# A change to a kernel

A Trainium2 kernel in raw Bass. Each change is traced through the code before it is run; then its result is given, and at the end why.

## The inputs

From the reference program:

~~~python
kernel_name = 'mk_decoder_postln_d1_seqx_r4_eae3f8'
~~~

The reference program's inputs, by name, type and shape:

~~~text
x: float32 [64, 128, 256]
ctx_768: float32 [64, 128, 192]
L0_attn_time_decay: float32 [256]
L0_attn_time_first: float32 [256]
L0_attn_Wk: float32 [256, 256]
L0_attn_Wv: float32 [256, 256]
L0_attn_Wr: float32 [256, 256]
L0_attn_Wo: float32 [256, 256]
L0_attn_ln_gamma: float32 [256]
L0_attn_ln_beta: float32 [256]
L0_xattn_Wq: float32 [256, 512]
L0_xattn_Wk: float32 [192, 512]
L0_xattn_Wv: float32 [192, 512]
L0_xattn_Wout: float32 [512, 256]
L0_xattn_bout: float32 [256]
L0_ffn_group_centroids: float32 [8, 256]
L0_ffn_expert_centroids: float32 [32, 256]
L0_ffn_bias: float32 [32]
L0_ffn_wg: float32 [32, 256, 512]
L0_ffn_wu: float32 [32, 256, 512]
L0_ffn_wd: float32 [32, 512, 256]
L0_ffn_sg: float32 [256, 512]
L0_ffn_su: float32 [256, 512]
L0_ffn_sd: float32 [512, 256]
~~~

## The kernel

This version passes the check below. Parts that the changes do not touch are left out, as marked.

~~~python
from contextlib import ExitStack
import concourse.bass as bass
from concourse import mybir
F32 = mybir.dt.float32
F32R = mybir.dt.float32r
I32 = mybir.dt.int32
U32 = mybir.dt.uint32
ALU = mybir.AluOpType
ACT = mybir.ActivationFunctionType
AX = mybir.AxisListType
P = 128
B, T, D = 64, 128, 256
TG = 4
NG = B // TG
GW = TG * T
GX = TG * D
DC = D // P
# ... lines 18 to 22 left out
HC = HID // P
E, G, K = 32, 8, 4
# ... lines 25 to 37 stand in the diff
def rows(x, g, j=0, n=TG):
    return x[:, bass.ds(g * GX + j * D, n * D)]
def grouped(ap, n=TG):
    return ap.rearrange("p (t d) -> p t d", t=n)
def apart(eng, past):
    eng.sem_inc(past, 1)
ONE = 1
DMA = 16
def begin(eng, *counts, dma=()):
    for c in counts:
        eng.sem_inc(c, ONE)
    for c in dma:
        eng.sem_inc(c, DMA)
class Parts:
    def __init__(self, nc, ctx, tag):
        self.nc, self.ctx, self.tag = nc, ctx, tag
    def sb(self, name, shape, dt=F32):
        return self.ctx.enter_context(self.nc.sbuf_tensor(self.tag + name, shape, dt))
    def bank(self, name):
        return self.ctx.enter_context(self.nc.psum_tensor(self.tag + name, [P, 512], F32))
    def sem(self, name):
        return self.ctx.enter_context(self.nc.semaphore(self.tag + name))
def setup_stage(nc, k, dram):
    with ExitStack() as ctx:
        p = Parts(nc, ctx, "c_")
        td, tf = p.sb("td", [P, DC]), p.sb("tf", [P, DC])
        zero, ones = p.sb("zero", [P, T]), p.sb("ones", [P, T])
# ... lines 65 to 71 left out
        iot, squared = p.sem("iot"), p.sem("squared")
        with nc.Block() as block:
# ... lines 74 to 84 left out
            def _(pool):
# ... lines 86 to 92 left out
                pool.affine_select(out=k.ident[:], in_=k.ident[:], compare_op=ALU.not_equal, fill=1.0, base=0,
                                   pattern=[[-1, P]], channel_multiplier=1).then_inc(ident, 1)
                pool.affine_select(out=k.before[:], in_=k.before[:], compare_op=ALU.is_gt, fill=0.0, base=0,
                                   pattern=[[1, P]], channel_multiplier=-1).then_inc(tri, 1)
                first = k.keep[:].rearrange("p (b t) -> p b t", b=TG)[:, :, 0:1]
# ... lines 98 to 104 stand in the diff
            def _(act):
# ... lines 106 to 109 left out
            def _(dve):
                dve.memset(zero[:], 0.0).then_inc(table, 1)
# ... lines 112 to 149 left out
        run, y = p.sb("run", [P, DC, GW]), p.sb("y", [P, DC, GW])
# ... lines 151 to 158 left out
        w_in, x_in = p.sem("w_in"), p.sem("x_in")
        stat_rdy, mv_rdy, ve_rdy, rs_rdy, off_rdy = (p.sem(n) for n in ("stat", "mv", "ve", "rs", "off"))
        xn_rdy, t_done, xnt_rdy = p.sem("xn"), p.sem("t_done"), p.sem("xnt")
# ... lines 162 to 165 left out
        def at_least(g, n):
            return not isinstance(g, int) or g >= n
# ... lines 168 to 286 left out
                def rstd(g, mv_s, used, ve_s, rs_s, off_s, mv_t, ve_t, nm_t, rs_t, off_t):
                    if at_least(g, 1):
                        pool.wait_ge(used, ONE + g)
                    pool.wait_ge(mv_s, ONE + g + 1)
                    apart(pool, k.past_pool)
                    pool.tensor_scalar(ve_t[:], mv_t[:, :, 1], EPS, None, ALU.add).then_inc(ve_s, 1)
                    pool.tensor_scalar(nm_t[:], mv_t[:, :, 0], -1.0, None, ALU.mult).then_inc(ve_s, 1)
                    pool.wait_ge(ve_s, ONE + 2 * (g + 1))
                    pool.tensor_tensor(rs_t[:], ve_t[:], k.mhalf[:], ALU.pow).then_inc(rs_s, 1)
                    pool.wait_ge(rs_s, ONE + g + 1)
                    pool.tensor_tensor(off_t[:], nm_t[:], rs_t[:], ALU.mult).then_inc(off_s, 1)
# ... lines 298 to 385 left out
class Plan:
    def __init__(self, k, p):
# ... lines 388 to 404 stand in the diff
            ins.then_inc(self.step, 1)
            dve.wait_ge(self.step, done[0])
# ... lines 407 to 409 left out
        for s in range(1, NSET):
            then(dve.tensor_scalar(more[:], taken[:], float(s * SETW), None, ALU.is_gt))
            then(dve.tensor_tensor(n_items[:], n_items[:], more[:], ALU.add))
# ... lines 413 to 434 stand in the diff
        sp.wait_ge(self.plan_in, 32)
def attention_stage(nc, k, dram):
    with ExitStack() as ctx:
# ... lines 438 to 440 left out
        xs, xt = p.sb("xs", [P, TG, D]), p.sb("xt", [P, DC, GW])
# ... lines 442 to 455 left out
        zero = p.sb("zero", [P, D])
# ... lines 457 to 464 left out
        dif, ex = p.sb("dif", [P, TG, K]), p.sb("ex", [P, TG, K])
        esum, er = p.sb("esum", [P, TG]), p.sb("er", [P, TG])
        hot, hit = p.sb("hot", [P, TG, K, E]), p.sb("hit", [P, TG, K, E])
        mask, sofar = p.sb("mask", [P, TG, E]), p.sb("sofar", [P, TG, E])
# ... lines 469 to 478 stand in the diff
        bank_v, bank_o = p.bank("v"), p.bank("o")
        w_in, wo_in = p.sem("w_in"), p.sem("wo_in")
        c_in = [p.sem(f"c_in{i}") for i in range(2)]
        a_done, a_out = ([p.sem(f"{n}{i}") for i in range(2)] for n in ("a_done", "a_out"))
        s_done, nb_rdy, e_rdy = p.sem("s_done"), p.sem("nb"), p.sem("e")
        rden_rdy, n_rdy, t_done, t_out = p.sem("rden"), p.sem("n"), p.sem("t_done"), p.sem("t_out")
        v_done, ot_rdy, o_done, h_rdy = p.sem("v_done"), p.sem("ot"), p.sem("o_done"), p.sem("h")
        xb_rdy, stat_rdy, mv_rdy, ve_rdy = p.sem("xb"), p.sem("stat"), p.sem("mv"), p.sem("ve")
        rs_rdy, x2_rdy, x2_out, xs_rdy = p.sem("rs"), p.sem("x2"), p.sem("x2_out"), p.sem("xs")
        rxs_rdy, nms_rdy, nrm_rdy, ex_rdy = p.sem("rxs"), p.sem("nms"), p.sem("nrm"), p.sem("ex")
        step, mask_rdy, slot_rdy, dif_rdy = p.sem("step"), p.sem("mask"), p.sem("slot"), p.sem("dif")
        scattered, tok_rdy = p.sem("scattered"), p.sem("tok")
        COUNTED = K + TG
        blank_rdy, blanked, half_rdy = p.sem("blank_rdy"), p.sem("blanked"), p.sem("half_rdy")
        INVERTED, GROUPED, CHOSEN, STEPS = 2, 11, 15, 23
        plan = Plan(k, p)
# ... lines 495 to 505 left out
        def whole(h):
# ... lines 507 to 512 left out
        def upto(h, kind, m):
# ... lines 514 to 517 left out
        def groups(eng, slot):
            for b in range(TG):
                slot(0, 0, b)
            def two(i):
                for par in (1, 0):
                    g = 2 * i + (1 if par else 2)
                    for b in range(TG):
                        slot(g, par, b)
            two(0)
            with eng.Fori(1, (NG - 2) // 2) as i:
                two(i)
            for b in range(TG):
                slot(NG - 1, 1, b)
# ... lines 531 to 534 left out
        with nc.Block() as block:
            @block.sync
            def _(sp):
                begin(sp, dma=(w_in, wo_in, *c_in, x2_out, filled, blanked))
                sp.dma_start(wq[:], dram["wq"].rearrange("(c p) n -> p c n", p=P)).then_inc(w_in, 16)
                sp.dma_start(wk[:], dram["wxk"].rearrange("(c p) n -> p c n", p=CC)).then_inc(w_in, 16)
                sp.dma_start(ct[0][:], ctx_d[:, :, 0:GW]).then_inc(c_in[0], 16)
                sp.dma_start(wv[:], dram["wxv"].rearrange("(c p) n -> p c n", p=CC)).then_inc(w_in, 16)
# ... lines 543 to 560 stand in the diff
                        for n in range(2):
                            sp.wait_ge(a_done[n], ONE + before(g + 1, n))
                            apart(sp, k.past_sp)
                        sp.dma_start(ct[par][:], ctx_d[:, :, bass.ds((g + 2) * GW, GW)]).then_inc(c_in[par], 16)
# ... lines 565 to 567 left out
                with sp.Fori(2, (NG - 2) // 2) as i:
                    turnover(i)
# ... lines 570 to 578 stand in the diff
                def fill(g, par, b, f):
                    for kind, m, i in jobs(g, b, f):
                        out = bank_a[i]
                        pe.wait_ge(a_out[i], ONE + before(g, i) + upto(g, kind, m) - 1)
# ... lines 583 to 716 left out
                def normed(g):
                    act.wait_ge(nms_rdy, ONE + g + 1)
                    for j in range(TG):
                        last = act.activation(rows(k.x, g, j, 1), rows(k.x, g, j, 1), ACT.Identity,
                                              bias=off[:, j:j + 1], scale=rs[:, j:j + 1])
                    last.then_inc(x2_rdy, 1)
# ... lines 723 to 746 left out
            def _(pool):
                pool.memset(zero[:], 0.0).then_inc(zero_rdy, 1)
                begin(pool, xs_rdy, xb_rdy, ve_rdy, rs_rdy, rxs_rdy, nms_rdy, nrm_rdy, tok_rdy, mask_rdy)
# ... lines 750 to 757 stand in the diff
                def stage(g):
                    pool.tensor_copy(xs[:], grouped(rows(k.x, g))).then_inc(xs_rdy, 1)
                    pool.tensor_tensor(grouped(rows(k.x, g)), grouped(rows(k.x, g)),
                                       k.bout[:, None, :].to_broadcast([P, TG, D]), ALU.add).then_inc(xb_rdy, 1)
                def rstd(g, first=False):
                    pool.wait_ge(mv_rdy, ONE + g + 1)
                    apart(pool, k.past_pool)
                    pool.tensor_scalar(ve[:], mv[:, :, 1], EPS, None, ALU.add).then_inc(ve_rdy, 1)
                    pool.tensor_scalar(nms[:], mv[:, :, 0], -1.0, None, ALU.mult).then_inc(ve_rdy, 1)
                    pool.tensor_scalar(dvar[:], mv[:, :, 1], float(D), None, ALU.mult).then_inc(ve_rdy, 1)
                    pool.wait_ge(ve_rdy, ONE + 3 * (g + 1))
                    if not first:
                        pool.wait_ge(x2_rdy, ONE + g)
                    pool.tensor_tensor(rs[:], ve[:], k.mhalf[:], ALU.pow).then_inc(rs_rdy, 1)
                    pool.wait_ge(rs_rdy, ONE + g + 1)
                    pool.tensor_tensor(off[:], nms[:], rs[:], ALU.mult).then_inc(nms_rdy, 1)
# ... lines 774 to 787 left out
                def counted(r):
# ... lines 789 to 801 left out
                    apart(pool, k.past_pool)
                def scatter(r, batches, paced):
                    for j in batches:
# ... lines 805 to 812 stand in the diff
                            pool.wait_ge(t_done, ONE + 2 * (TG * (r + 3) + 2))
                        apart(pool, k.past_pool)
# ... lines 815 to 827 stand in the diff
                        for i in range(2):
                            pool.wait_ge(a_done[i], ONE + before(g + 1, i) + upto(g + 1, "t", i))
                        apart(pool, k.past_pool)
# ... lines 831 to 858 left out
            def _(dve):
# ... lines 860 to 917 left out
                def place(r):
                    then = Steps(r, CHOSEN)
                    h = r + 3
                    dve.wait_ge(a_out[0], ONE + before(h, 0) + upto(h, "rp", 0))
                    then(dve.tensor_scalar(base[:], esel[:], float(ES), None, ALU.mult))
                    dve.wait_ge(ex_rdy, ONE + r + 1)
# ... lines 924 to 930 stand in the diff
                    then(dve.tensor_tensor(far[:], far[:], pos[:], ALU.add))
                    dve.tensor_tensor(slot_i[:], far[:], base[:], ALU.add).then_inc(slot_rdy, 1)
                    assert then.done == STEPS, then.done
# ... lines 934 to 1019 left out
def split_product(pe, out, chunks):
    last = None
    for n, ((lh, ll), (rh, rl)) in enumerate(chunks):
        for t, (a, b) in enumerate(((lh, rh), (lh, rl), (ll, rh))):
            last = pe.matmul(out, a, b, start=(n == 0 and t == 0), stop=(n == len(chunks) - 1 and t == 2))
    return last
def expert_stage(nc, k, dram):
    with ExitStack() as ctx:
        p = Parts(nc, ctx, "e_")
        raw_g = [p.sb(f"raw_g{i}", [P, DC, HID]) for i in range(2)]
        raw_u = [p.sb(f"raw_u{i}", [P, DC, HID]) for i in range(2)]
        raw_d = [p.sb(f"raw_d{i}", [P, HC, D]) for i in range(2)]
# ... lines 1032 to 1039 stand in the diff
        hid = [p.sb(f"hid{i}", [P, SETW]) for i in range(2)]
        ht = [[p.sb(f"ht{i}{h}", [P, HC, SETW], F32R) for h in "hl"] for i in range(2)]
        out = [p.sb(f"out{i}", [RT, TI, D]) for i in range(2)]
        bank_t = [p.bank(f"t{i}") for i in range(2)]
        bank_g = [p.bank(f"g{i}") for i in range(2)]
        bank_u = [p.bank(f"u{i}") for i in range(2)]
# ... lines 1046 to 1052 stand in the diff
        wh_rdy, wl_rdy, out_rdy = p.sem("wh"), p.sem("wl"), p.sem("out")
# ... lines 1054 to 1060 stand in the diff
        PIECES = [(raw_g, wg, 0), (raw_g, wg, 1), (raw_u, wu, 0), (raw_u, wu, 1)]
        assert len(PIECES) == HC == 4 and DC == 2
        def at_least(w, n):
            return not isinstance(w, int) or w >= n
        def items_of(eng):
            return eng.value_load(k.plan[0:1, 2:3], min_val=1, max_val=E * NSET)
        def rounds(eng, first, again):
# ... lines 1068 to 1072 left out
            more = eng.value_load(k.plan[0:1, 3:4], min_val=0, max_val=E * NSET - 1) // 2
            return more + 1, more * 2 + 1
        with nc.Block() as block:
            @block.sync
            def _(sp):
# ... lines 1078 to 1099 left out
                def load_down(w, a):
                    e = expert(w)
# ... lines 1102 to 1130 stand in the diff
                                          (dest_in[a], used)):
                        sp.wait_ge(landed, DMA + 16 * times)
                        apart(sp, k.past_sp)
            @block.gpsimd
            def _(pool):
# ... lines 1136 to 1145 left out
                def down_low(w, par):
                    if at_least(w, 2):
                        pool.wait_ge(d_done, ONE + NP * (w - 1))
                    for m in range(HC):
# ... lines 1150 to 1169 stand in the diff
                    gather(1, 1, 0)
                    item(0, 0, 0)
                    item(1, 1, 0)
                def again(i):
# ... lines 1174 to 1189 stand in the diff
                def turn(w, a, i):
                    pe.wait_ge(x_in[a], 16 * TI * (i + 1))
# ... lines 1192 to 1198 left out
                def up(w, a):
                    pe.wait_ge(xl_rdy, ONE + DC * (w + 1))
                    pe.wait_ge(wl_rdy, ONE + HC * (w + 1))
                    for m in range(HC):
                        job = HC * w + m
                        for wt, bank, used, done in ((wg, bank_g, sg_rdy, g_done), (wu, bank_u, hid_rdy, u_done)):
                            if at_least(job, 2):
                                pe.wait_ge(used, ONE + job - 1)
# ... lines 1207 to 1210 left out
                def down(w, a):
# ... lines 1212 to 1222 stand in the diff
                def first():
# ... lines 1224 to 1236 left out
                used, last = rounds(pe, first, again)
                down(last, 1)
            @block.scalar
            def _(act):
# ... lines 1241 to 1265 left out
                def item(w, a, i):
                    for m in range(HC):
                        job = HC * w + m
                        act.wait_ge(g_done, ONE + job + 1)
                        if at_least(job, 2):
                            act.wait_ge(hid_rdy, ONE + job - 1)
                        act.activation(sg[m % 2][:], bank_g[m % 2][:, 0:SETW], ACT.Silu).then_inc(sg_rdy, 1)
                        weights_high(w + 1, 1 - a, i + a, m)
                        if m:
                            hidden_high(w, a, m - 1)
                    hidden_high(w, a, HC - 1)
                    turned(w + 1)
                    down_high(w, a, i)
# ... lines 1279 to 1284 left out
                def again(i):
                    item(2 * i, 0, i)
                    item(2 * i + 1, 1, i)
                rounds(act, first, again)
# ... lines 1289 to 1295 stand in the diff
                    dve.tensor_tensor(parts[par][1][:, c, :], raw[par][:, c, :], parts[par][0][:, c, :].bitcast(F32),
                                      ALU.subtract).then_inc(wl_rdy, 1)
# ... lines 1298 to 1306 left out
                def item(w, a):
                    for m in range(HC):
                        job = HC * w + m
                        dve.wait_ge(sg_rdy, ONE + job + 1)
                        dve.wait_ge(u_done, ONE + job + 1)
                        if at_least(job, 2):
                            dve.wait_ge(hl_rdy, ONE + job - 1)
                        dve.tensor_tensor(hid[m % 2][:], sg[m % 2][:], bank_u[m % 2][:, 0:SETW], ALU.mult)\
                           .then_inc(hid_rdy, 1)
                        weights_low(w + 1, 1 - a, m)
                        if m:
                            hidden_low(w, a, m - 1)
                    hidden_low(w, a, HC - 1)
                    turned(w + 1)
                def gated(w, a, i):
                    dve.wait_ge(dest_in[a], DMA + 16 * (i + 1))
                    gate = dest[a][:].bitcast(F32)
# ... lines 1324 to 1331 stand in the diff
                    turned(0)
                    item(0, 0)
# ... lines 1334 to 1340 left out
                used, last = rounds(dve, first, again)
                gated(last, 1, used - 1)
def combine_stage(nc, k, dram):
    with ExitStack() as ctx:
        p = Parts(nc, ctx, "f_")
# ... lines 1346 to 1351 stand in the diff
        stat, mv = p.sb("stat", [P, TG, 6]), p.sb("mv", [P, TG, 2])
        ve, rs = p.sb("ve", [P, TG]), p.sb("rs", [P, TG])
        bank_t = [p.bank(f"t{i}") for i in range(2)]
        bank_g = [p.bank(f"g{i}") for i in range(2)]
# ... lines 1356 to 1369 stand in the diff
            group(0, 0, 0)
            group(1, 1, 0)
            with eng.Fori(1, NG // 2 - 1) as i:
                group(2 * i, 0, i)
                group(2 * i + 1, 1, i)
            group(NG - 2, 0, NG // 2 - 1)
            group(NG - 1, 1, NG // 2 - 1)
        def is_last(g):
            return isinstance(g, int) and g == NG - 1
# ... lines 1379 to 1423 stand in the diff
                def turn(g, a, i):
                    pe.wait_ge(xs_in[a], DMA + 16 * (i + 1))
# ... lines 1426 to 1453 left out
                def group(g, a, i):
                    up(g)
                    if not is_last(g):
                        turn(g + 1, 1 - a, i + a)
                    if at_least(g, 1):
                        down(g - 1, 1 - a)
# ... lines 1460 to 1464 left out
            def _(act):
# ... lines 1466 to 1476 left out
                def group(g, a, i):
                    for m in range(HC):
                        job = HC * g + m
                        act.wait_ge(g_done, ONE + job + 1)
                        if at_least(job, 2):
                            act.wait_ge(hid_rdy, ONE + job - 1)
                        act.activation(sg[m % 2][:], bank_g[m % 2][:], ACT.Silu).then_inc(sg_rdy, 1)
                        if m:
                            hidden_high(g, a, m - 1)
                    hidden_high(g, a, HC - 1)
                    if not is_last(g):
                        turned(g + 1)
# ... lines 1489 to 1494 left out
            def _(dve):
# ... lines 1496 to 1501 left out
                def hidden_low(g, a, m):
                    dve.wait_ge(hh_rdy, ONE + HC * g + m + 1)
# ... lines 1504 to 1510 stand in the diff
                        dve.wait_ge(d_done, ONE + 2 * g + h + 1)
                        dve.tensor_tensor(res[a][:, 2 * h:2 * h + 2, :],
                                          bank_d[h][:].rearrange("p (t d) -> p t d", t=2),
                                          acc[a][:, 2 * h:2 * h + 2, :], ALU.add).then_inc(sum_rdy, 1)
                def moments(g, a):
                    dve.wait_ge(sum_rdy, ONE + 2 * (g + 1))
# ... lines 1517 to 1526 left out
                def normed(g, a):
                    dve.wait_ge(rs_rdy, ONE + g + 1)
                    for j in range(TG):
                        last = dve.tensor_scalar(res[a][:, j, :], res[a][:, j, :], mv[:, j, 0:1], rs[:, j:j + 1],
                                                 ALU.subtract, ALU.mult)
                    last.then_inc(res_rdy, 1)
                def group(g, a, i):
                    for m in range(HC):
                        job = HC * g + m
                        dve.wait_ge(sg_rdy, ONE + job + 1)
                        dve.wait_ge(u_done, ONE + job + 1)
                        if at_least(job, 2):
                            dve.wait_ge(hl_rdy, ONE + job - 1)
                        dve.tensor_tensor(hid[m % 2][:], sg[m % 2][:], bank_u[m % 2][:], ALU.mult).then_inc(hid_rdy, 1)
                        if m:
# ... lines 1542 to 1554 stand in the diff
                       .then_inc(xl_rdy, 1)
                for i, w in enumerate((wg, wu, wd)):
                    dve.wait_ge(wh_rdy, i + 1)
                    dve.tensor_tensor(w[1][:], raw[i][:], w[0][:].bitcast(F32), ALU.subtract).then_inc(wl_rdy, 1)
# ... lines 1559 to 1566 left out
def build(nc, dram):
    with ExitStack() as ctx:
        def sb(name, shape, dt=F32):
            return ctx.enter_context(nc.sbuf_tensor(name, shape, dt))
        k = Kept()
        k.ident, k.before, k.ones = sb("ident", [P, P]), sb("before", [P, P]), sb("ones", [P, P])
        k.mhalf = sb("mhalf", [P, TG])
        k.td, k.tf, k.gam, k.bet = (sb(n, [P, DC]) for n in ("td", "tf", "gam", "bet"))
        k.decay, k.keep = sb("decay", [P, DC, T]), sb("keep", [P, GW])
# ... lines 1576 to 1588 stand in the diff
            attention_stage(nc, k, dram)
# ... lines 1590 to 1614 left out
~~~

## The check

Each version is built for the chip and then run in the instruction-level simulator with its race detector on. The run must end, and the outputs must be finite and agree with the reference within bounds. A version can fail by a data race, a semaphore race, a deadlock, NaN or inf, wrong values, a read of memory that it has not written, or a refusal by the build. The simulator fills memory that was never written with NaN and refuses most reads of bytes that still belong to an earlier tile. The race detector takes semaphore waits and drains, with what follows from them, as order. Queue order serves between TensorE's matmuls and transposes, except in the row-tile case below; on another engine it does not order a compute instruction's write after an earlier compute instruction's read, whatever the distance. It also counts as data races, when nothing orders them, two engines on one PSUM bank and 32-partition quadrant, reads included; two matmuls from different row tiles of one tiling mode into one bank and quadrant; and two Pool instructions in which different Q7 cores both read or both write the same 16 partitions, the cores being counted from each operand's start partition. A wait on an engine's compute instruction covers its earlier compute instructions. Most reads of SBUF or PSUM bytes last written under another tensor's name are refused, padding included.

## Change 1, to the kernel above

~~~diff
--- before.py
+++ after.py
@@ -25,13 +25,13 @@
 EG = E // G
 NTOP = G // 2
 CAP = int(B * T / E * K * 1.25)
-TI, RT = 4, 112
+TI, RT = 2, 128
 SETW = TI * RT
 NSET = -(-CAP // SETW)
 ES = NSET * SETW
+PARTS = -(-(E * NSET + 3) // P)
 SLOTS = E * ES
 FAR = 4 * SLOTS
-BLANKS = max(n for n in range(1, P + 1) if (E * NSET + 1) % n == 0)
 EPS = 1e-5
 SCALE = DH ** -0.5
 NEG = 1e9
@@ -98,7 +98,6 @@
                 pool.memset(first, 0.0).then_inc(tri, 1)
                 pool.iota(k.iota_e[:], pattern=[[1, E]], base=0, channel_multiplier=0,
                           allow_small_or_imprecise_dtypes=True).then_inc(iot, 1)
-                pool.iota(k.tok[:], pattern=[[T, TG]], base=0, channel_multiplier=1).then_inc(iot, 1)
                 pool.wait_ge(cent, 1)
                 pool.tensor_tensor(nrm[:, 1:2], nrm[:, 0:1], half[0:G + E, :], ALU.pow).then_inc(root, 1)
             @block.scalar
@@ -388,17 +387,18 @@
         self.k = k
         self.taken, self.n_items, self.more = (p.sb(n, [P, E]) for n in ("taken", "n_items", "more"))
         self.ones, self.upto, self.whole = (p.sb(n, [P, E]) for n in ("p_ones", "upto", "whole"))
-        self.item, self.col, self.col_i = p.sb("item", [P, 1]), p.sb("col", [P, 4]), p.sb("col_i", [P, 4], I32)
+        self.item, self.col = p.sb("item", [P, PARTS]), p.sb("col", [P, PARTS, 4])
+        self.col_i = p.sb("col_i", [P, PARTS, 4], I32)
         self.item_rdy, self.total, self.step, self.listed, self.plan_in = \
             (p.sem(n) for n in ("item_rdy", "total", "plan_step", "listed", "plan_in"))
     def totals(self, pe, bank):
         pe.matmul(bank[:, 0:E], self.k.ones[:], self.k.count[:], start=True, stop=True).then_inc(self.total, 1)
     def numbers(self, pool):
-        pool.iota(self.item[:], pattern=[[0, 1]], base=0, channel_multiplier=1,
+        pool.iota(self.item[:], pattern=[[P, PARTS]], base=0, channel_multiplier=1,
                   allow_small_or_imprecise_dtypes=True).then_inc(self.item_rdy, 1)
     def make(self, dve, bank):
         taken, n_items, more, ones = self.taken, self.n_items, self.more, self.ones
-        upto, whole, item, col, col_i = self.upto, self.whole, self.item, self.col, self.col_i
+        upto, whole, item = self.upto, self.whole, self.item
         done = [0]
         def then(ins):
             done[0] += 1
@@ -413,22 +413,24 @@
         then(dve.memset(ones[:], 1.0))
         then(dve.tensor_tensor_scan(upto[:], ones[:], n_items[:], 0.0, ALU.mult, ALU.add))
         dve.wait_ge(self.item_rdy, 1)
-        then(dve.tensor_scalar(whole[:], upto[:], item[:, 0:1], None, ALU.is_le))
-        then(dve.tensor_reduce(col[:, 0:1], whole[:], AX.X, ALU.add))
-        then(dve.tensor_tensor(more[:], n_items[:], whole[:], ALU.mult))
-        then(dve.tensor_reduce(col[:, 1:2], more[:], AX.X, ALU.add))
-        then(dve.tensor_tensor(col[:, 2:3], item[:], col[:, 1:2], ALU.subtract))
-        then(dve.tensor_scalar(col[:, 2:3], col[:, 2:3], float(SETW), None, ALU.mult))
-        then(dve.tensor_scalar(col[:, 3:4], col[:, 0:1], float(ES), None, ALU.mult))
-        then(dve.tensor_tensor(col[:, 3:4], col[:, 3:4], col[:, 2:3], ALU.add))
-        then(dve.tensor_scalar(col_i[:, 0:1], col[:, 3:4], float(SLOTS), None, ALU.min))
-        then(dve.tensor_scalar(col_i[:, 1:2], col[:, 0:1], float(E - 1), None, ALU.min))
-        then(dve.tensor_copy(col_i[:, 2:3], upto[:, E - 1:E]))
-        dve.tensor_scalar(col_i[:, 3:4], upto[:, E - 1:E], -1.0, None, ALU.add).then_inc(self.listed, 1)
+        for part in range(PARTS):
+            col, col_i = self.col[:, part, :], self.col_i[:, part, :]
+            then(dve.tensor_scalar(whole[:], upto[:], item[:, part:part + 1], None, ALU.is_le))
+            then(dve.tensor_reduce(col[:, 0:1], whole[:], AX.X, ALU.add))
+            then(dve.tensor_tensor(more[:], n_items[:], whole[:], ALU.mult))
+            then(dve.tensor_reduce(col[:, 1:2], more[:], AX.X, ALU.add))
+            then(dve.tensor_tensor(col[:, 2:3], item[:, part:part + 1], col[:, 1:2], ALU.subtract))
+            then(dve.tensor_scalar(col[:, 2:3], col[:, 2:3], float(SETW), None, ALU.mult))
+            then(dve.tensor_scalar(col[:, 3:4], col[:, 0:1], float(ES), None, ALU.mult))
+            then(dve.tensor_tensor(col[:, 3:4], col[:, 3:4], col[:, 2:3], ALU.add))
+            then(dve.tensor_scalar(col_i[:, 0:1], col[:, 3:4], float(SLOTS), None, ALU.min))
+            then(dve.tensor_scalar(col_i[:, 1:2], col[:, 0:1], float(E - 1), None, ALU.min))
+            then(dve.tensor_copy(col_i[:, 2:3], upto[:, E - 1:E]))
+            dve.tensor_scalar(col_i[:, 3:4], upto[:, E - 1:E], -1.0, None, ALU.add).then_inc(self.listed, 1)
     def deliver(self, sp):
         k = self.k
-        sp.wait_ge(self.listed, 1)
-        sp.dma_start(k.plan_d, self.col_i[:]).then_inc(self.plan_in, 16)
+        sp.wait_ge(self.listed, PARTS)
+        sp.dma_start(k.plan_d.rearrange("(h p) f -> p h f", p=P), self.col_i[:]).then_inc(self.plan_in, 16)
         sp.wait_ge(self.plan_in, 16)
         sp.dma_start(k.plan[:], k.plan_d.rearrange("w f -> (w f)").rearrange("(a n) -> a n", a=1))\
           .then_inc(self.plan_in, 16)
@@ -469,10 +471,10 @@
         pos, kept = p.sb("pos", [P, TG, K]), p.sb("kept", [P, TG, K])
         base = p.sb("base", [P, TG, K])
         far, slot_i = p.sb("far", [P, TG, K]), p.sb("slot_i", [P, TG, K], I32)
-        pair = p.sb("pair", [P, TG, K, 2], I32)
-        pair_gate = pair[:].bitcast(F32)[:, :, :, 1]
-        blank = p.sb("blank", [BLANKS, SETW, 2], I32)
-        zero_rdy, filled, pair_rdy = p.sem("zero_rdy"), p.sem("filled"), p.sem("pair")
+        entry = p.sb("entry", [P, TG, K, 3], I32)
+        entry_gate = entry[:].bitcast(F32)[:, :, :, 2]
+        blank = p.sb("blank", [E + 1, SETW, 3], I32)
+        zero_rdy, filled, entry_rdy = p.sem("zero_rdy"), p.sem("filled"), p.sem("entry")
         bank_a = [p.bank(f"a{i}") for i in range(2)]
         bank_s = [p.bank(f"s{i}") for i in range(2)]
         bank_t = [p.bank(f"t{i}") for i in range(2)]
@@ -543,18 +545,19 @@
                 sp.dma_start(wo[:], dram["wout"].rearrange("(c p) n -> p c n", p=P)).then_inc(wo_in, 16)
                 sp.dma_start(ct[1][:], ctx_d[:, :, GW:2 * GW]).then_inc(c_in[1], 16)
                 spare = zero[0:RT, None, :].to_broadcast([RT, TI, D])
-                sp.wait_ge(blank_rdy, 2)
-                sp.dma_start(k.slot_tok.rearrange("(p m n) a -> p m (n a)", p=BLANKS, n=SETW),
-                             blank[:].rearrange("p n a -> p (n a)")[:, None, :]
-                             .to_broadcast([BLANKS, (E * NSET + 1) // BLANKS, 2 * SETW])).then_inc(blanked, 16)
+                sp.wait_ge(blank_rdy, 3)
+                each = blank[0:E].rearrange("p n a -> p (n a)")[:, None, :].to_broadcast([E, NSET, 3 * SETW])
+                sp.dma_start(k.slot_tok[0:SLOTS, :].rearrange("(e s n) a -> e s (n a)", e=E, n=SETW), each).then_inc(blanked, 16)
+                sp.dma_start(k.slot_tok[SLOTS:SLOTS + SETW, :].rearrange("(e n) a -> e (n a)", e=1),
+                             blank[E:E + 1].rearrange("p n a -> p (n a)")).then_inc(blanked, 16)
                 sp.wait_ge(zero_rdy, 1)
-                for d in (k.x2_d, k.acc_d):
-                    sp.dma_start(d[B * T:B * T + SETW, :].rearrange("(p n) d -> p n d", n=TI), spare).then_inc(filled, 16)
+                sp.dma_start(k.x2_d[B * T:B * T + SETW, :].rearrange("(p n) d -> p n d", n=TI), spare).then_inc(filled, 16)
                 def store(g):
+                    sp.dma_start(k.part_d[bass.ds(g * GW * K, GW * K), :].rearrange("(p n) d -> p n d", p=P),
+                                 zero[:, None, :].to_broadcast([P, GW * K // P, D])).then_inc(filled, 16)
                     sp.wait_ge(x2_rdy, ONE + g + 1)
-                    for d in (k.x2_d, k.acc_d):
-                        sp.dma_start(d[bass.ds(g * GW, GW), :].rearrange("(b t) d -> t b d", b=TG),
-                                     grouped(rows(k.x, g))).then_inc(x2_out, 16)
+                    sp.dma_start(k.x2_d[bass.ds(g * GW, GW), :].rearrange("(b t) d -> t b d", b=TG),
+                                 grouped(rows(k.x, g))).then_inc(x2_out, 16)
                 def turnover(i):
                     for par in range(2):
                         g = 2 * i + par
@@ -570,9 +573,9 @@
                 store(NG - 2)
                 store(NG - 1)
                 plan.deliver(sp)
-                sp.wait_ge(x2_out, DMA + 32 * NG)
-                sp.wait_ge(filled, DMA + 32)
-                sp.wait_ge(blanked, DMA + 16)
+                sp.wait_ge(x2_out, DMA + 16 * NG)
+                sp.wait_ge(filled, DMA + 16 * (NG + 1))
+                sp.wait_ge(blanked, DMA + 32)
             @block.tensor
             def _(pe):
                 begin(pe, *a_done, s_done, t_done, v_done, o_done)
@@ -750,8 +753,10 @@
                 pool.memset(blank[:], 0).then_inc(blank_rdy, 1)
                 pool.wait_ge(blank_rdy, 1)
                 pool.iota(blank[:, :, 0], pattern=[[1, SETW]], base=B * T, channel_multiplier=0).then_inc(blank_rdy, 1)
-                apart(pool, k.past_pool)
-                pool.tensor_copy(pair[:, :, :, 0], k.tok[:, :, None].to_broadcast([P, TG, K])).then_inc(pair_rdy, 1)
+                pool.iota(blank[:, :, 1], pattern=[[1, SETW]], base=B * T * K, channel_multiplier=SETW).then_inc(blank_rdy, 1)
+                pool.iota(entry[:, :, :, 0], pattern=[[T, TG], [0, K]], base=0, channel_multiplier=1).then_inc(entry_rdy, 1)
+                pool.iota(entry[:, :, :, 1], pattern=[[K * T, TG], [1, K]], base=0, channel_multiplier=K)\
+                    .then_inc(entry_rdy, 1)
                 pool.memset(r_half[:], 0.5).then_inc(half_rdy, 1)
                 plan.numbers(pool)
                 pool.wait_ge(half_rdy, 1)
@@ -805,8 +810,8 @@
                         if j == 0:
                             pool.wait_ge(slot_rdy, ONE + r + 1)
                             pool.wait_ge(tok_rdy, ONE + r)
-                            pool.wait_ge(pair_rdy, 1)
-                            pool.wait_ge(blanked, DMA + 16)
+                            pool.wait_ge(entry_rdy, 2)
+                            pool.wait_ge(blanked, DMA + 32)
                         elif paced and j < 3:
                             pool.wait_ge(v_done, ONE + TG * (r + 2) + 3 + j)
                         elif paced:
@@ -815,13 +820,14 @@
                         for q in range(K):
                             pool.indirect_dma_start(
                                 k.slot_tok, bass.IndirectOffsetOnAxis(ap=slot_i[:, j, q:q + 1], axis=0),
-                                pair[:, j, q, :], None, bounds_check=SLOTS - 1, oob_is_err=False)\
+                                entry[:, j, q, :], None, bounds_check=SLOTS - 1, oob_is_err=False)\
                                 .then_inc(scattered, 16)
                     if TG - 1 in batches:
                         pool.wait_ge(scattered, 16 * TG * K * (r + 1))
                         apart(pool, k.past_pool)
-                        pool.tensor_scalar(pair[:, :, :, 0], pair[:, :, :, 0], float(GW), None, ALU.add)\
-                            .then_inc(tok_rdy, 1)
+                        for n, step_by in enumerate((GW, GW * K)):
+                            last = pool.tensor_scalar(entry[:, :, :, n], entry[:, :, :, n], float(step_by), None, ALU.add)
+                        last.then_inc(tok_rdy, 1)
                 def around(g):
                     after = not isinstance(g, int)
                     if after or g + 2 < NG:
@@ -924,7 +930,7 @@
                     then(dve.tensor_reduce(esum[:], ex[:], AX.X, ALU.add))
                     then(dve.reciprocal(er[:], esum[:]))
                     dve.wait_ge(tok_rdy, ONE + r)
-                    then(dve.tensor_tensor(pair_gate, ex[:], er[:, :, None].to_broadcast([P, TG, K]), ALU.mult))
+                    then(dve.tensor_tensor(entry_gate, ex[:], er[:, :, None].to_broadcast([P, TG, K]), ALU.mult))
                     then(dve.tensor_reduce(pos[:], hit[:], AX.X, ALU.add))
                     then(dve.tensor_scalar(kept[:], pos[:], float(CAP), None, ALU.is_lt))
                     then(dve.tensor_scalar(far[:], kept[:], -1.0, -float(FAR), ALU.add, ALU.mult))
@@ -1032,8 +1038,8 @@
         wg = [[p.sb(f"wg{i}{h}", [P, DC, HID], F32R) for h in "hl"] for i in range(2)]
         wu = [[p.sb(f"wu{i}{h}", [P, DC, HID], F32R) for h in "hl"] for i in range(2)]
         wd = [[p.sb(f"wd{i}{h}", [P, HC, D], F32R) for h in "hl"] for i in range(2)]
-        tok = [p.sb(f"tok{i}", [RT, TI, 2], I32) for i in range(2)]
-        dest = [p.sb(f"dest{i}", [RT, TI, 2], I32) for i in range(2)]
+        tok = [p.sb(f"tok{i}", [RT, TI, 3], I32) for i in range(2)]
+        dest = [p.sb(f"dest{i}", [RT, TI, 3], I32) for i in range(2)]
         xg = [p.sb(f"xg{i}", [RT, TI, D]) for i in range(2)]
         xt = [p.sb(f"xt{h}", [P, DC, SETW], F32R) for h in "hl"]
         sg = [p.sb(f"sg{i}", [P, SETW]) for i in range(2)]
@@ -1046,7 +1052,7 @@
         bank_d = [p.bank(f"d{i}") for i in range(2)]
         g_in, u_in, d_in, tok_in, x_in, dest_in = ([p.sem(f"{n}{i}") for i in range(2)]
                                                    for n in ("g_in", "u_in", "d_in", "tok_in", "x_in", "dest_in"))
-        added = p.sem("added")
+        put = [p.sem(f"put{i}") for i in range(2)]
         t_done, xh_rdy, xl_rdy = p.sem("t_done"), p.sem("xh"), p.sem("xl")
         g_done, u_done, d_done = p.sem("g_done"), p.sem("u_done"), p.sem("d_done")
         sg_rdy, hid_rdy, hh_rdy, hl_rdy = p.sem("sg"), p.sem("hid"), p.sem("hh"), p.sem("hl")
@@ -1054,7 +1060,8 @@
         dh_rdy, dl_rdy = p.sem("dh"), p.sem("dl")
         ROUNDS = E * NSET // 2
         NP = TI // 2
-        OUT = ONE + 2 * TI
+        assert NP == 1
+        OUT = ONE + 3 * TI
         gate_d = dram["eg"].rearrange("e (c p) n -> p e c n", p=P)
         up_d = dram["eu"].rearrange("e (c p) n -> p e c n", p=P)
         down_d = dram["ed"].rearrange("e (c p) n -> p e c n", p=P)
@@ -1102,29 +1109,29 @@
                     if at_least(w, 2):
                         sp.wait_ge(dl_rdy, ONE + HC * (w - 1))
                     sp.dma_start(raw_d[a][:], one(down_d, e)).then_inc(d_in[a], 16)
-                def load_dest(w, a):
+                def load_dest(w, a, i):
                     start = slots(w)
-                    if at_least(w, 2):
-                        sp.wait_ge(added, 16 * TI * (w - 1))
+                    if at_least(i, 1):
+                        sp.wait_ge(put[a], 16 * TI * i)
                         apart(sp, k.past_sp)
                     sp.dma_start(dest[a][:], k.slot_tok[bass.ds(start, SETW), :].rearrange("(p n) a -> p n a", n=TI))\
                         .then_inc(dest_in[a], 16)
-                def item(w, a):
+                def item(w, a, i):
                     load_tok(w + 2, a)
                     load_up(w + 2, a)
                     load_down(w + 1, 1 - a)
-                    load_dest(w, a)
+                    load_dest(w, a, i)
                 def first():
                     load_tok(0, 0)
                     load_up(0, 0)
                     load_down(0, 0)
                     load_tok(1, 1)
                     load_up(1, 1)
-                    item(0, 0)
-                    item(1, 1)
+                    item(0, 0, 0)
+                    item(1, 1, 0)
                 def again(i):
-                    item(2 * i, 0)
-                    item(2 * i + 1, 1)
+                    item(2 * i, 0, i)
+                    item(2 * i + 1, 1, i)
                 used, last = rounds(sp, first, again)
                 for a in range(2):
                     for landed, times in ((g_in[a], used + 1), (u_in[a], used + 1), (d_in[a], used + 1 - a),
@@ -1150,20 +1157,16 @@
                         pool.wait_ge(dh_rdy, ONE + HC * w + m + 1)
                         pool.tensor_tensor(wd[par][1][:, m, :], raw_d[par][:, m, :], wd[par][0][:, m, :].bitcast(F32),
                                            ALU.subtract).then_inc(dl_rdy, 1)
-                def add_rows(w, a):
+                def put_rows(w, a):
                     pool.wait_ge(out_rdy, OUT + TI * (w + 1))
                     apart(pool, k.past_pool)
                     for n in range(TI):
-                        pool.indirect_dma_start(k.acc_d, bass.IndirectOffsetOnAxis(ap=dest[a][:, n, 0:1], axis=0),
-                                                out[a][:, n, :], None, compute_op=ALU.add).then_inc(added, 16)
+                        pool.indirect_dma_start(k.part_d, bass.IndirectOffsetOnAxis(ap=dest[a][:, n, 1:2], axis=0),
+                                                out[a][:, n, :], None).then_inc(put[a], 16)
                 def item(w, a, i):
                     gather(w + 2, a, i + 1)
                     if at_least(w, 2):
-                        pool.wait_ge(u_done, ONE + HC * w + 2)
-                        apart(pool, k.past_pool)
-                        pool.wait_ge(dest_in[1 - a], DMA + 16 * (i + a))
-                        apart(pool, k.past_pool)
-                        add_rows(w - 2, a)
+                        put_rows(w - 2, a)
                     down_low(w, a)
                 def first():
                     gather(0, 0, 0)
@@ -1174,16 +1177,13 @@
                     item(2 * i, 0, i)
                     item(2 * i + 1, 1, i)
                 used, last = rounds(pool, first, again)
-                pool.wait_ge(dest_in[1], DMA + 16 * used)
-                apart(pool, k.past_pool)
-                add_rows(last - 1, 0)
-                pool.wait_ge(added, 16 * TI * last)
-                apart(pool, k.past_pool)
-                add_rows(last, 1)
+                put_rows(last - 1, 0)
+                put_rows(last, 1)
                 pool.wait_ge(x_in[1], 16 * TI * (used + 1))
                 apart(pool, k.past_pool)
-                pool.wait_ge(added, 16 * TI * (last + 1))
-                apart(pool, k.past_pool)
+                for a in range(2):
+                    pool.wait_ge(put[a], 16 * TI * used)
+                    apart(pool, k.past_pool)
             @block.tensor
             def _(pe):
                 begin(pe, t_done, g_done, u_done, d_done)
@@ -1212,11 +1212,11 @@
                     pe.wait_ge(hl_rdy, ONE + HC * (w + 1))
                     pe.wait_ge(dl_rdy, ONE + HC * (w + 1))
                     for h in range(NP):
-                        if at_least(w, 1):
-                            pe.wait_ge(out_rdy, OUT + TI * (w - 1) + 2 * h + 2)
+                        if at_least(w, 2):
+                            pe.wait_ge(out_rdy, OUT + TI * (w - 2) + 2 * h + 2)
                         for t in (2 * h, 2 * h + 1):
                             rows_ = slice(t * RT, (t + 1) * RT)
-                            last = split_product(pe, bank_d[h][0:RT, (t % 2) * D:(t % 2 + 1) * D],
+                            last = split_product(pe, bank_d[a][0:RT, (t % 2) * D:(t % 2 + 1) * D],
                                                  [((ht[a][0][:, c, rows_], ht[a][1][:, c, rows_]),
                                                    (wd[a][0][:, c, :], wd[a][1][:, c, :])) for c in range(HC)])
                         last.then_inc(d_done, 1)
@@ -1289,7 +1289,7 @@
             @block.vector
             def _(dve):
                 begin(dve, xl_rdy, hid_rdy, hl_rdy, wl_rdy, out_rdy)
-                dve.sem_inc(out_rdy, 2 * TI)
+                dve.sem_inc(out_rdy, 3 * TI)
                 def weights_low(w, par, m):
                     raw, parts, c = PIECES[m]
                     dve.wait_ge(wh_rdy, ONE + HC * w + m + 1)
@@ -1324,8 +1324,8 @@
                     for n in range(TI):
                         if n % 2 == 0:
                             dve.wait_ge(d_done, ONE + NP * w + n // 2 + 1)
-                        dve.tensor_scalar(out[a][:, n, :], bank_d[n // 2][0:RT, (n % 2) * D:(n % 2 + 1) * D],
-                                          gate[:, n, 1:2], None, ALU.mult).then_inc(out_rdy, 1)
+                        dve.tensor_scalar(out[a][:, n, :], bank_d[a][0:RT, (n % 2) * D:(n % 2 + 1) * D],
+                                          gate[:, n, 2:3], None, ALU.mult).then_inc(out_rdy, 1)
                 def first():
                     for m in range(HC):
                         weights_low(0, 0, m)
@@ -1346,6 +1346,8 @@
         raw = [p.sb("raw_g", [P, DC, HID]), p.sb("raw_u", [P, DC, HID]), p.sb("raw_d", [P, HC, D])]
         wg, wu, wd = ([p.sb(f"w{n}{h}", raw[i].shape, F32R) for h in "hl"] for i, n in enumerate("gud"))
         xs, acc, res = ([p.sb(f"{n}{i}", [P, TG, D]) for i in range(2)] for n in ("xs", "acc", "res"))
+        part = [p.sb(f"part{i}", [P, TG, K, D]) for i in range(2)]
+        both = p.sb("both", [P, TG, D])
         xt = [p.sb(f"xt{h}", [P, DC, GW], F32R) for h in "hl"]
         sg, hid = ([p.sb(f"{n}{i}", [P, GW]) for i in range(2)] for n in ("sg", "hid"))
         ht = [[p.sb(f"ht{i}{h}", [P, HC, GW], F32R) for h in "hl"] for i in range(2)]
@@ -1356,14 +1358,16 @@
         bank_u = [p.bank(f"u{i}") for i in range(2)]
         bank_d = [p.bank(f"d{i}") for i in range(2)]
         w_in = p.sem("w_in")
-        xs_in, acc_in, stored = ([p.sem(f"{n}{i}") for i in range(2)] for n in ("xs_in", "acc_in", "stored"))
+        xs_in, part_in, stored = ([p.sem(f"{n}{i}") for i in range(2)] for n in ("xs_in", "part_in", "stored"))
+        acc_rdy = p.sem("acc")
         wh_rdy, wl_rdy, xl_rdy, hh_rdy, hl_rdy = (p.sem(n) for n in ("wh", "wl", "xl", "hh", "hl"))
         t_done, xh_rdy, g_done, u_done = p.sem("t_done"), p.sem("xh"), p.sem("g_done"), p.sem("u_done")
         sg_rdy, hid_rdy, d_done, sum_rdy = p.sem("sg"), p.sem("h"), p.sem("d_done"), p.sem("sum")
         stat_rdy, mv_rdy, ve_rdy = p.sem("stat"), p.sem("mv"), p.sem("ve")
         rs_rdy, res_rdy = p.sem("rs"), p.sem("res")
         out_d = dram["out"].rearrange("b t d -> t b d")
-        x2_rows, acc_rows = (d[0:B * T, :].rearrange("(b t) d -> t b d", t=T) for d in (k.x2_d, k.acc_d))
+        x2_rows = k.x2_d[0:B * T, :].rearrange("(b t) d -> t b d", t=T)
+        part_rows = k.part_d[0:B * T * K, :].rearrange("(b t q) d -> t b (q d)", t=T, q=K)
         def at_least(g, n):
             return not isinstance(g, int) or g >= n
         def groups(eng, group):
@@ -1379,45 +1383,64 @@
         with nc.Block() as block:
             @block.sync
             def _(sp):
-                begin(sp, dma=(w_in, *xs_in, *acc_in, *stored,))
+                begin(sp, dma=(w_in, *xs_in, *part_in, *stored,))
                 def fetch(g, a):
                     sp.dma_start(xs[a][:], x2_rows[:, bass.ds(g * TG, TG), :]).then_inc(xs_in[a], 16)
-                def fetch_acc(g, a):
-                    sp.dma_start(acc[a][:], acc_rows[:, bass.ds(g * TG, TG), :]).then_inc(acc_in[a], 16)
+                def fetch_part(g, a):
+                    sp.dma_start(part[a][:].rearrange("p t q d -> p t (q d)"),
+                                 part_rows[:, bass.ds(g * TG, TG), :]).then_inc(part_in[a], 16)
                 def store(g, a):
                     sp.wait_ge(res_rdy, ONE + g + 1)
                     sp.dma_start(out_d[:, bass.ds(g * TG, TG), :], res[a][:]).then_inc(stored[a], 16)
+                def group(g, a, i):
+                    if at_least(g, 2):
+                        store(g - 2, a)
+                    if not isinstance(g, int) or g + 2 < NG:
+                        sp.wait_ge(acc_rdy, ONE + 4 * (g + 1))
+                        apart(sp, k.past_sp)
+                        fetch(g + 2, a)
+                        fetch_part(g + 2, a)
                 fetch(0, 0)
                 for w, name in zip(raw, ("sg", "su", "sd")):
                     sp.dma_start(w[:], dram[name].rearrange("(c p) n -> p c n", p=P)).then_inc(w_in, 16)
                 fetch(1, 1)
-                fetch_acc(0, 0)
-                fetch_acc(1, 1)
-                with sp.Fori(0, NG // 2 - 1) as i:
-                    for a in range(2):
-                        g = 2 * i + a
-                        sp.wait_ge(t_done, ONE + DC * (g + 1))
-                        apart(sp, k.past_sp)
-                        fetch(g + 2, a)
-                        sp.wait_ge(sum_rdy, ONE + 2 * (g + 1))
-                        apart(sp, k.past_sp)
-                        fetch_acc(g + 2, a)
-                        store(g, a)
+                fetch_part(0, 0)
+                fetch_part(1, 1)
+                groups(sp, group)
                 store(NG - 2, 0)
                 store(NG - 1, 1)
                 for a in range(2):
                     sp.wait_ge(stored[a], DMA + 16 * (NG // 2))
             @block.gpsimd
             def _(pool):
-                begin(pool, ve_rdy, rs_rdy)
+                begin(pool, ve_rdy, rs_rdy, acc_rdy)
                 def rstd(g):
                     pool.wait_ge(mv_rdy, ONE + g + 1)
                     apart(pool, k.past_pool)
                     pool.tensor_scalar(ve[:], mv[:, :, 1], EPS, None, ALU.add).then_inc(ve_rdy, 1)
                     pool.wait_ge(ve_rdy, ONE + g + 1)
                     pool.tensor_tensor(rs[:], ve[:], k.mhalf[:], ALU.pow).then_inc(rs_rdy, 1)
-                with pool.Fori(0, NG) as g:
-                    rstd(g)
+                def parts(g, a, i):
+                    pool.wait_ge(part_in[a], DMA + 16 * (i + 1))
+                    pool.wait_ge(xs_in[a], DMA + 16 * (i + 1))
+                    pool.wait_ge(t_done, ONE + DC * (g + 1))
+                    if at_least(g, 2):
+                        pool.wait_ge(sum_rdy, ONE + 2 * (g - 1))
+                    apart(pool, k.past_pool)
+                    to = acc[a]
+                    for n, (out, x, y) in enumerate(((to, part[a][:, :, 0, :], part[a][:, :, 1, :]),
+                                                     (both, part[a][:, :, 2, :], part[a][:, :, 3, :]),
+                                                     (to, to[:], both[:]), (to, to[:], xs[a][:]))):
+                        if n >= 2:
+                            pool.wait_ge(acc_rdy, ONE + 4 * g + n)
+                        pool.tensor_tensor(out[:], x, y, ALU.add).then_inc(acc_rdy, 1)
+                def group(g, a, i):
+                    if at_least(g, 2):
+                        rstd(g - 2)
+                    parts(g, a, i)
+                groups(pool, group)
+                rstd(NG - 2)
+                rstd(NG - 1)
             @block.tensor
             def _(pe):
                 begin(pe, t_done, g_done, u_done, d_done)
@@ -1504,7 +1527,7 @@
                     dve.tensor_tensor(ht[a][1][:, m, :], hid[m % 2][:], ht[a][0][:, m, :].bitcast(F32), ALU.subtract)\
                        .then_inc(hl_rdy, 1)
                 def summed(g, a, i):
-                    dve.wait_ge(acc_in[a], DMA + 16 * (i + 1))
+                    dve.wait_ge(acc_rdy, ONE + 4 * (g + 1))
                     if at_least(i, 1):
                         dve.wait_ge(stored[a], DMA + 16 * i)
                     for h in range(2):
@@ -1542,13 +1565,13 @@
                             hidden_low(g, a, m - 1)
                         if m == 0 and at_least(g, 2):
                             moments(g - 2, a)
-                        if m == 2 and at_least(g, 2):
-                            normed(g - 2, a)
                     hidden_low(g, a, HC - 1)
                     if not is_last(g):
                         turned(g + 1)
                     if at_least(g, 1):
                         summed(g - 1, 1 - a, i - 1 + a)
+                    if at_least(g, 2):
+                        normed(g - 2, a)
                 for c in range(DC):
                     dve.wait_ge(xh_rdy, ONE + c + 1)
                     dve.tensor_tensor(xt[1][:, c, :], bank_t[c][:], xt[0][:, c, :].bitcast(F32), ALU.subtract)\
@@ -1576,13 +1599,13 @@
         k.wkv_in = sb("wkv_in", [P, DC, GW + 1])
         k.bout, k.ebias = sb("bout", [P, D]), sb("ebias", [P, E])
         k.cent, k.iota_e = sb("cent", [P, DC, G + E]), sb("iota_e", [P, E])
-        k.tok, k.count = sb("tok", [P, TG], I32), sb("count", [P, E])
+        k.count = sb("count", [P, E])
         k.past_dve, k.past_pool, k.past_sp = (ctx.enter_context(nc.semaphore(f"past_{n}")) for n in ("dve", "pool", "sp"))
         k.x2_d = nc.dram_tensor("x2_rows", [B * T + SETW, D], F32).ap()
-        k.acc_d = nc.dram_tensor("sum_rows", [B * T + SETW, D], F32).ap()
-        k.plan = sb("plan", [1, 4 * P], I32)
-        k.plan_d = nc.dram_tensor("item_list", [P, 4], I32).ap()
-        k.slot_tok = nc.dram_tensor("slot_token", [SLOTS + SETW, 2], I32).ap()
+        k.part_d = nc.dram_tensor("part_rows", [B * T * K + (E + 1) * SETW, D], F32).ap()
+        k.plan = sb("plan", [1, 4 * P * PARTS], I32)
+        k.plan_d = nc.dram_tensor("item_list", [P * PARTS, 4], I32).ap()
+        k.slot_tok = nc.dram_tensor("slot_token", [SLOTS + SETW, 3], I32).ap()
         setup_stage(nc, k, dram)
         with nc.sbuf_tensor("x", [P, B * D], F32) as k.x:
             mixer_stage(nc, k, dram)
~~~

### Trace

1. Hunks in order.
- Constants: TI, RT = 2, 128; SETW 256; CAP = 8192/32·4·1.25 = 1280; NSET 5; ES 1280; SLOTS 40960; PARTS = ceil(163/128) = 2; NP 1.
- Setup: the `k.tok` iota and one `iot` increment go.
- Plan: `item`, `col`, `col_i` gain a PARTS axis; `make` loops over parts; `listed` waits for 2.
- Attention: `pair` becomes `entry` (token, part row, gate); `blank` is [33, 256, 3]; new zero-fill of `part_d` on `filled`; counts of `blanked`, `filled`, `x2_out` change; two Pool adds on `entry`.
- Expert: `added` becomes `put[a]`; plain scatter into `part_d`; `bank_d[a]`; OUT = 1 + 3·2 = 7; two Pool waits per item removed.
- Combine: `part`, `both`, `acc_rdy`; Pool sums four parts and `xs`; SP loop rewritten; `normed` moved.
- Build: `part_d`, `plan`, `plan_d`, `slot_tok` resized.

2. `iot`. It now gets one increment. The diff alters no wait on it, so a left-out wait is unchanged. Waiting lines, if any, are left out.

3. Plan loop. Does part 1 overwrite `whole` before part 0 has read it? Every instruction but the last of a part is wrapped in `then`, which waits on `step`. The unwrapped one reads `upto` and writes `col_i[:, part, 3:4]`. Part 1 writes `whole`, `more` and its own slices only. `sp.wait_ge(self.listed, PARTS)` asks for 2 increments from one engine. Item numbers are p + 128·part, and `(h p) f -> p h f` puts item w at row w. Items up to 162 fit in 256 rows.

4. Blank and entry iotas. `blank_rdy`: memset 1, wait 1, two iotas give 3; SP waits 3. Columns 0 and 1 are different bytes from the same start partition, so the cores coincide. Blank part rows run 32768 + 256e + n, at most 32768 + 33·256 − 1, inside `part_d`. One item has 256 distinct destination rows. Sets of one expert share their spare rows: item w (last set) and earlier sets of that expert are full except the last, so blanks occur once per expert. The padding item uses partition 32's rows; at most one such item is scattered (`more * 2 + 1`). `blanked` = 16 + 32 matches two DMAs. `entry` column 1 is 4(128j + p) + q, plus 2048 per group, matching `(b t q)`.

5. Removed `apart(pool, ...)` before the entry writes: no register wait precedes it there, and `entry_rdy` 2 is waited at j == 0. The two adds follow `wait_ge(scattered, 16·TG·K·(r+1))`; `tok_rdy` rides on the last, and a wait on it covers the earlier add. Round r+1 waits `tok_rdy` ≥ 2 + r before scattering.

6. Zero-fill. `store(g)` fills rows 2048g..2048g+2047 from `zero`, after `zero_rdy`. `filled` ends at 16 + 16 (x2 spare) + 16·16 = 16 + 16·17, as waited. `x2_out` gets 16 stores: 16 + 256. Dropped tokens keep zeros. Spare `part_d` rows are written, never read.

7. Expert `out_rdy`. Start 1 + 6 = 7; after `gated(w)` it is 7 + 2(w+1). `put_rows(w)` waits exactly that. It reads `dest[a]`; `gated(w)` waited `dest_in[a]`, so the load is ordered through DVE. PE `down(w)` waits 7 + 2(w−2) + 2 = end of `gated(w−2)`, the last reader of `bank_d[a]`. For symbolic w = 1 the value would be 7, already met. The bank holds 2·256 = 512 columns.

8. What orders `gated(w)` writing `out[a]` after the scatter of w−2 read it? `load_dest(w, a, i)` waits `put[a]` ≥ 32i. Parity a has had i scatters of two DMAs before item 2i + a, so 32i is the full count. `gated` waits `dest_in[a]` ≥ 16 + 16(i+1), closing the chain. Can the scatter of w fill that count early? It waits for `gated(w)`, which follows the load. Final waits: `used` items per parity, 32·used.

9. Expert deadlock? Pool `item(w)`: gather(w+2), `put_rows(w−2)`, `down_low(w)`. `gated(w−2)` needs `down(w−2)` (needs `down_low(w−2)`, earlier) and `load_dest(w−2)` (needs put of w−4, earlier). SP `item(w)` issues `load_tok(w+2)` and `load_down(w+1)` (needs `dl_rdy` of w−1) before waiting on put of w−2; Pool's gather(w+2) is fed first. The position of `gated` in DVE's loop is left out. The printed waits form no cycle.

10. Combine Pool `parts(g)`. `acc_rdy` starts at 1, four increments a group. n=0 writes `acc[a]` after `sum_rdy` ≥ 1 + 2(g−1), the end of `summed(g−2)`. n=2 waits 1 + 4g + 2, n=3 waits 1 + 4g + 3. 

11. `both`: n=1 of group g writes it; n=2 of group g−1 read it. Queue order gives nothing on Pool. But n=3 of g−1 waited `acc_rdy` ≥ 1 + 4(g−1) + 3, which is the completion of n=2, before anything of group g issues. That wait closes it. All operands start at partition 0, all SBUF, legal for Pool.

12. SP `group(g)`: refill of `xs[a]`, `part[a]` waits `acc_rdy` ≥ 1 + 4(g+1). Pool waited `t_done` ≥ 1 + 2(g+1), so PE's reads of `xs[a]` are covered. Last fetch is at g = 13 for group 15; groups 14, 15 skip it. `stored[a]`: 8 each.

13. Moved `normed`. DVE group g: `moments(g−2)` at m=0, then `summed(g−1)`, `normed(g−2)`. Pool group g: `rstd(g−2)` waits `mv_rdy` of g−2 (early in DVE group g), then `parts(g)`, needed by `summed(g)` in DVE group g+1. `summed(g−1)` waits `stored[1−a]` for store(g−3), issued in SP group g−1 after `normed(g−3)` in DVE group g−1; SP reached it after `acc_rdy` of g−2. No cycle. For g=2: store(0) waits `normed(0)` at the end of DVE group 2, then fetch(4) after `parts(2)`; `turned(3)` needs only fetch(3), from SP group 1, after `parts(1)`. `turned(4)` is in group 3. It resolves.

14. `mv` and `rs` are single buffers. `normed(g−2)` reads `mv` at the end of group g; `moments(g−1)` rewrites it at m=0 of group g+1, same engine. Between them DVE waits on `sg_rdy`, `u_done`, `hl_rdy` ≥ 1 + job − 1 (job = 4(g+1), so `hidden_low(g, 2)`) and, in `moments`, `sum_rdy` ≥ 1 + 2g, the end of `summed(g−1)`. Both DVE producers precede `normed(g−2)` now. Before the change `normed` stood at m=2, ahead of `summed`, so the `sum_rdy` wait covered it. That cover is gone. `sg_rdy` and `u_done` of job 4(g+1) rest on `xl_rdy`, `hid_rdy`, all issued before `normed`.

15. Does something in `moments` restore it? `stat` is written first and `mv` is a separate tensor with `stat_rdy` and `mv_rdy`. The pattern implies a wait on `stat_rdy`, whose instructions come after `normed(g−2)` in DVE's queue; such a wait covers earlier DVE instructions. The body of `moments` is left out, but a same-engine read of `stat` needs that wait per the Trainium skill, VectorE: DVE Perf Modes. Then `rs` is also closed: `rstd(g−1)` waits `mv_rdy`, later than `normed(g−2)`.

16. Space. Combine adds `part` 2·16 KiB and `both` 4 KiB; `k.x` is closed or not in left-out lines, so the total cannot be formed. `blank` goes from 3.5 to 3 KiB; expert tiles shrink; `plan` grows 2 KiB. A check by `setup`: no other growth.

17. Weighing. No printed line shows a certain fault. The riskiest new access is the rewrite of `mv` after the moved `normed`, closed only by a `stat_rdy` wait inside `moments`; next is `out[a]`, closed by `sp.wait_ge(put[a], 16 * TI * i)`. Residual risks are a race in the expert stage after the removed waits and combine-stage space. The forecast is a pass.

Verdict before the run: it passes the check (chance of passing: 62 in 100).

### Result

The version passed the check. It also gave the right result on a Trainium2 chip.

## Why change 1 passed

A near version failed with a data race:

~~~text
RaceCondition: Single-core race (core 0)
WRITE(part_rows) without proper synchronization with prior op WRITE(part_rows) that updates e_put0 to 1456, but this WRITE only waited on e_put0 >= 1440. Both are SDMA packets (numbered per (queue, engine) ring, over the whole run, in the order their producers registered them): prior is packet #624 on SWDGE queue 0 (qPoolDynamic) engine 0; current is packet #626 on SWDGE queue 0 (qPoolDynamic) engine 0: same ring (engine 0), but no packet from #624 up to (not including) #626 carries DMB or WB, and a bit on the later packet itself orders nothing before it. Remedy: DMB or WB on the earlier packe [cut]
[cut]
~~~

From that version to this one (the hunks that bear on the fault; 3 others are left out):

~~~diff
--- before.py
+++ after.py
@@ -475,5 +474,5 @@
         entry = p.sb("entry", [P, TG, K, 3], I32)
         entry_gate = entry[:].bitcast(F32)[:, :, :, 2]
-        blank = p.sb("blank", [BLANKS, SETW, 3], I32)
+        blank = p.sb("blank", [E + 1, SETW, 3], I32)
         zero_rdy, filled, entry_rdy = p.sem("zero_rdy"), p.sem("filled"), p.sem("entry")
         bank_a = [p.bank(f"a{i}") for i in range(2)]
@@ -548,7 +547,8 @@
                 spare = zero[0:RT, None, :].to_broadcast([RT, TI, D])
                 sp.wait_ge(blank_rdy, 3)
-                sp.dma_start(k.slot_tok.rearrange("(p m n) a -> p m (n a)", p=BLANKS, n=SETW),
-                             blank[:].rearrange("p n a -> p (n a)")[:, None, :]
-                             .to_broadcast([BLANKS, (E * NSET + 1) // BLANKS, 3 * SETW])).then_inc(blanked, 16)
+                each = blank[0:E].rearrange("p n a -> p (n a)")[:, None, :].to_broadcast([E, NSET, 3 * SETW])
+                sp.dma_start(k.slot_tok[0:SLOTS, :].rearrange("(e s n) a -> e s (n a)", e=E, n=SETW), each).then_inc(blanked, 16)
+                sp.dma_start(k.slot_tok[SLOTS:SLOTS + SETW, :].rearrange("(e n) a -> e (n a)", e=1),
+                             blank[E:E + 1].rearrange("p n a -> p (n a)")).then_inc(blanked, 16)
                 sp.wait_ge(zero_rdy, 1)
                 sp.dma_start(k.x2_d[B * T:B * T + SETW, :].rearrange("(p n) d -> p n d", n=TI), spare).then_inc(filled, 16)
@@ -754,5 +754,5 @@
                 pool.wait_ge(blank_rdy, 1)
                 pool.iota(blank[:, :, 0], pattern=[[1, SETW]], base=B * T, channel_multiplier=0).then_inc(blank_rdy, 1)
-                pool.iota(blank[:, :, 1], pattern=[[1, SETW]], base=B * T * K, channel_multiplier=0).then_inc(blank_rdy, 1)
+                pool.iota(blank[:, :, 1], pattern=[[1, SETW]], base=B * T * K, channel_multiplier=SETW).then_inc(blank_rdy, 1)
                 pool.iota(entry[:, :, :, 0], pattern=[[T, TG], [0, K]], base=0, channel_multiplier=1).then_inc(entry_rdy, 1)
                 pool.iota(entry[:, :, :, 1], pattern=[[K * T, TG], [1, K]], base=0, channel_multiplier=K)\
@@ -1603,5 +1603,5 @@
         k.past_dve, k.past_pool, k.past_sp = (ctx.enter_context(nc.semaphore(f"past_{n}")) for n in ("dve", "pool", "sp"))
         k.x2_d = nc.dram_tensor("x2_rows", [B * T + SETW, D], F32).ap()
-        k.part_d = nc.dram_tensor("part_rows", [B * T * K + SETW, D], F32).ap()
+        k.part_d = nc.dram_tensor("part_rows", [B * T * K + (E + 1) * SETW, D], F32).ap()
         k.plan = sb("plan", [1, 4 * P * PARTS], I32)
         k.plan_d = nc.dram_tensor("item_list", [P * PARTS, 4], I32).ap()
~~~

The weakest place is the new plain scatter into `part_d`. `put_rows` writes every row that `dest[a][:, n, 1:2]` names, blank slots included. `load_dest` waits on `put[a]` only for item w−2, so that wait does not order the scatter of item w after that of item w−1. After the loop `put_rows(last - 1, 0)` and `put_rows(last, 1)` follow each other with no wait on `put` between them, so they must name different rows.

The iota `base=B * T * K, channel_multiplier=SETW` keeps this right. Partition e of `blank` names spare rows 32768 + 256e + n, and `each` copies that row into expert e's five sets. Partition 32 serves the padding set, and `part_d` grows to `(E + 1) * SETW` spare rows. An expert's slots fill in order, so an expert has at most one listed set with blanks.

The near version had `channel_multiplier=0` and `SETW` spare rows, so all blanks shared rows 32768 to 33023. Its message names two `WRITE(part_rows)`: the earlier raises `e_put0` to 1456 = 16·91, and the later waited for 1440 = 32·45. With 32 per item, the earlier is the first DMA of item 90; the later is likely a DMA of item 91.

The rule comes from the message, and the Trainium skill, DMA: Bandwidth & Descriptors, agrees: one queue does not order two DMA writes. The shared rows are never read, so harm on a chip is unclear (not run).

The trace in hindsight. Step 4 decided it: spare rows 32768 + 256e + n are distinct per expert, with blanks in one listed set each. Step 8 closed `out[a]` and `dest[a]` with 32·i. Step 17 ranked `mv` first and did not name the spare rows.

Step 13 is true: its counts recompute correctly. Step 16 is false in "no other growth": `entry` takes 192 bytes a partition where `pair` took 128, and `item`, `col` and `col_i` double. These sizes are small and did not change the result.

Steps 2, 9, 15 and 16 rested on left-out lines, and step 15 inferred the `stat_rdy` wait. The pass settles `iot`, the expert loop, the `mv` rewrite and combine-stage space for this input.

To carry over. When padding slots of an indirect scatter point at spare rows, list which scatters can be in flight together and check that their spare rows differ, even if nothing reads them. A per-parity wait orders item w only after item w−2.
